# Splitting the final FFN item and the output transpose into column halves, and regrouping the second context split

A Trainium2 kernel in raw Bass, reviewed for correctness before it was run.

## The reference

~~~python
import numpy as np
import jax
import jax.numpy as jnp
def _softmax(x, axis=-1):
    return jax.nn.softmax(x, axis=axis)
def _gelu(x):
    return jax.nn.gelu(x, approximate=True)
def _silu(x):
    return jax.nn.silu(x)
def _sigmoid(x):
    return jax.nn.sigmoid(x)
def _layernorm(x, axis=-1, eps=1e-05):
    m = jnp.mean(x, axis=axis, keepdims=True)
    v = jnp.var(x, axis=axis, keepdims=True)
    return (x - m) / jnp.sqrt(v + eps)
def _scatter_add(tgt, idx, src, axis=0):
    return tgt.at[idx].add(src)
def _segment_sum(src, seg, n):
    return jax.ops.segment_sum(src, seg, n)
kernel_name = 'mk_xattn_ffn_d1_seqx_r8_5ab14e'
def setup_inputs(seed: int=0):
    np.random.seed(seed)
    _w = jnp.asarray
    def _rec_inputs():
        import jax
        import jax.numpy as jnp
        _rk = jax.random.key(seed)
        x = -0.000125 + 0.9999 * jax.random.normal(jax.random.fold_in(_rk, 1), (4, 256, 256), jnp.float32)
        _lenS = 256 - jax.random.randint(jax.random.fold_in(_rk, 7), (4,), 0, max(1, 256 // 4) + 1, jnp.int32)
        _lenS2 = 256 - jax.random.randint(jax.random.fold_in(_rk, 8), (4,), 0, max(1, 256 // 4) + 1, jnp.int32)
        itok_BxS_13_99985 = jax.random.randint(jax.random.fold_in(_rk, 11), (4, 256), 13, 99986, jnp.int32)
        _ctx_2048P = jax.random.normal(jax.random.fold_in(_rk, 12), (4, 16, 256), jnp.float32)
        _ctx_2048c = jax.random.dirichlet(jax.random.fold_in(_rk, 512), 0.3 * jnp.ones((16,), jnp.float32), (4, 256))
        _ctx_2048t = jnp.einsum('bsk,bkd->bsd', _ctx_2048c, _ctx_2048P)
        _ctx_2048t = _ctx_2048t * jax.lax.rsqrt(jnp.mean(jnp.square(_ctx_2048t)) + 1e-12) * 0.953939
        ctx_2048 = 6.82029e-06 + 0.0200006 * (_ctx_2048t + 0.3 * jax.random.normal(jax.random.fold_in(_rk, 612), (4, 256, 256), jnp.float32))
        return (x, itok_BxS_13_99985, ctx_2048)
    x, itok_BxS_13_99985, ctx_2048 = _rec_inputs()
    def _L0_xattn_setup():
        import jax, jax.numpy as jnp
        import numpy as np
        B, S, D = (4, 512, 256)
        E = 4
        F = 1024 // E
        VOCAB = 12500
        key = jax.random.key(seed)
        k1, k2, k3, k4, k5 = jax.random.split(key, 5)
        hidden_states = jax.random.normal(k1, (B, S, D), dtype=jnp.float32)
        token_ids = jax.random.randint(k2, (B, S), 0, VOCAB, dtype=jnp.int64)
        Wg = jax.random.normal(k3, (E, F, D), dtype=jnp.float32) * 0.02
        Wu = jax.random.normal(k4, (E, F, D), dtype=jnp.float32) * 0.02
        Wd = jax.random.normal(k5, (E, D, F), dtype=jnp.float32) * 0.02
        return {'hidden_states': hidden_states, 'token_ids': token_ids, 'Wg': Wg, 'Wu': Wu, 'Wd': Wd}
    _L0_xattn_all = _L0_xattn_setup()
    _L0_xattn_in = {k: v for k, v in _L0_xattn_all.items() if k in ()}
    del _L0_xattn_all
    def _L0_ffn_setup():
        import jax, jax.numpy as jnp
        import numpy as np
        BLOCK_SIZE = 32
        HIDDEN_SIZE = 256
        MLP_DIM = 2048
        NVFP4_LUT = jnp.array([0.0, 0.5, 1.0, 1.5, 2.0, 3.0, 4.0, 6.0, 0.0, -0.5, -1.0, -1.5, -2.0, -3.0, -4.0, -6.0], dtype=jnp.float32)
        def dequant_nvfp4(W_packed, scales, block=BLOCK_SIZE):
            N = W_packed.shape[0]
            low = W_packed & 15
            high = W_packed >> 4 & 15
            idx = jnp.stack([low, high], axis=-1).reshape(N, -1)
            vals = NVFP4_LUT[idx]
            K = vals.shape[1]
            vals = vals.reshape(N, K // block, block) * scales[:, :, None]
            return vals.reshape(N, K)
        key = jax.random.key(seed)
        ks = jax.random.split(key, 7)
        x = jax.random.normal(ks[0], (4, 32, HIDDEN_SIZE), dtype=jnp.float32)
        gate_W_packed = jax.random.randint(ks[1], (MLP_DIM, HIDDEN_SIZE // 2), 0, 32, dtype=jnp.int32)
        gate_scales = jax.random.uniform(ks[2], (MLP_DIM, HIDDEN_SIZE // BLOCK_SIZE), dtype=jnp.float32) * 0.1 + 0.001
        up_W_packed = jax.random.randint(ks[3], (MLP_DIM, HIDDEN_SIZE // 2), 0, 32, dtype=jnp.int32)
        up_scales = jax.random.uniform(ks[4], (MLP_DIM, HIDDEN_SIZE // BLOCK_SIZE), dtype=jnp.float32) * 0.1 + 0.001
        down_W_packed = jax.random.randint(ks[5], (HIDDEN_SIZE, MLP_DIM // 2), 0, 32, dtype=jnp.int32)
        down_scales = jax.random.uniform(ks[6], (HIDDEN_SIZE, MLP_DIM // BLOCK_SIZE), dtype=jnp.float32) * 0.1 + 0.001
        return {'x': x, 'gate_W_packed': gate_W_packed, 'gate_scales': gate_scales, 'up_W_packed': up_W_packed, 'up_scales': up_scales, 'down_W_packed': down_W_packed, 'down_scales': down_scales}
    _L0_ffn_all = _L0_ffn_setup()
    _L0_ffn_in = {k: v for k, v in _L0_ffn_all.items() if k in ('gate_W_packed', 'gate_scales', 'up_W_packed', 'up_scales', 'down_W_packed', 'down_scales')}
    del _L0_ffn_all
    return {'x': x, 'itok_BxS_13_99985': itok_BxS_13_99985, 'ctx_2048': ctx_2048, 'L0_ffn_gate_W_packed': _L0_ffn_in['gate_W_packed'], 'L0_ffn_gate_scales': _L0_ffn_in['gate_scales'], 'L0_ffn_up_W_packed': _L0_ffn_in['up_W_packed'], 'L0_ffn_up_scales': _L0_ffn_in['up_scales'], 'L0_ffn_down_W_packed': _L0_ffn_in['down_W_packed'], 'L0_ffn_down_scales': _L0_ffn_in['down_scales']}
def reference(x, itok_BxS_13_99985, ctx_2048, L0_ffn_gate_W_packed, L0_ffn_gate_scales, L0_ffn_up_W_packed, L0_ffn_up_scales, L0_ffn_down_W_packed, L0_ffn_down_scales):
    import jax
    import jax.numpy as jnp
    def _L0_xattn_ref(hidden_states, token_ids, Wg, Wu, Wd):
        import jax, jax.numpy as jnp
        import numpy as np
        B, S, D = (4, 512, 256)
        E = 4
        F = 1024 // E
        VOCAB = 12500
        tokens_per_expert = VOCAB // E
        tid = jnp.clip(token_ids, 0, VOCAB - 1)
        expert_ids = jnp.minimum(tid // tokens_per_expert, E - 1)
        out = jnp.zeros_like(hidden_states)
        for e in range(E):
            g = jax.nn.silu(jnp.einsum('bsd,fd->bsf', hidden_states, Wg[e]))
            u = jnp.einsum('bsd,fd->bsf', hidden_states, Wu[e])
            y = jnp.einsum('bsf,df->bsd', g * u, Wd[e])
            out = jnp.where((expert_ids == e)[..., None], y, out)
        return out
    def _L0_ffn_ref(x, gate_W_packed, gate_scales, up_W_packed, up_scales, down_W_packed, down_scales):
        import jax, jax.numpy as jnp
        import numpy as np
        BLOCK_SIZE = 32
        HIDDEN_SIZE = 256
        MLP_DIM = 2048
        NVFP4_LUT = jnp.array([0.0, 0.5, 1.0, 1.5, 2.0, 3.0, 4.0, 6.0, 0.0, -0.5, -1.0, -1.5, -2.0, -3.0, -4.0, -6.0], dtype=jnp.float32)
        def dequant_nvfp4(W_packed, scales, block=BLOCK_SIZE):
            N = W_packed.shape[0]
            low = W_packed & 15
            high = W_packed >> 4 & 15
            idx = jnp.stack([low, high], axis=-1).reshape(N, -1)
            vals = NVFP4_LUT[idx]
            K = vals.shape[1]
            vals = vals.reshape(N, K // block, block) * scales[:, :, None]
            return vals.reshape(N, K)
        B, S, H = x.shape
        xt = x.reshape(B * S, H)
        Wg = dequant_nvfp4(gate_W_packed, gate_scales)
        Wu = dequant_nvfp4(up_W_packed, up_scales)
        Wd = dequant_nvfp4(down_W_packed, down_scales)
        gate = jnp.einsum('th,nh->tn', xt, Wg)
        up = jnp.einsum('th,nh->tn', xt, Wu)
        gelu = jnp.tanh(0.7978845608028654 * (gate + 0.044715 * gate ** 3)) * gate * 0.5 + gate * 0.5
        inter = gelu * up
        out = jnp.einsum('tn,hn->th', inter, Wd)
        return out.reshape(B, S, H)
    x = x + _L0_xattn_ref(_layernorm(x, axis=-1), itok_BxS_13_99985, ctx_2048, ctx_2048, ctx_2048)
    x = x + _L0_ffn_ref(_layernorm(x, axis=-1), L0_ffn_gate_W_packed, L0_ffn_gate_scales, L0_ffn_up_W_packed, L0_ffn_up_scales, L0_ffn_down_W_packed, L0_ffn_down_scales)
    return x
_drawn_inputs = setup_inputs
def setup_inputs(seed=0):
    import zlib
    import numpy as np
    out = dict(_drawn_inputs(seed))
    spreads = {}
    factors = {}
    for name, (base, spread) in spreads.items():
        noise = np.random.default_rng([zlib.crc32(name.encode()), seed]).standard_normal(out[name].shape)
        drawn = base * np.exp(spread * noise) if base else spread * noise
        out[name] = jnp.asarray(drawn.astype(out[name].dtype))
    for name, factor in factors.items():
        out[name] = (out[name] * factor).astype(out[name].dtype)
    return out
~~~

## The kernel before

This version passed the check below.

~~~python
import concourse.bass as bass
from concourse import mybir
from contextlib import ExitStack
P = 128
TOKENS, D = 1024, 256
TT = TOKENS // P
KT = D // P
CHUNK = 512
CT = CHUNK // P
E = 4
EF = E * 256
QI = E * KT
EI = 2 * QI
PER_EXPERT = 12500 // E
EPS = 1e-5
WARM_UP = 10
N = 2048
NT = N // P
NPAIR = NT // 2
BLOCK = 32
FP4_SHIFT = 64.0
EARLY = 2
LATE = NPAIR - EARLY
H_AT = {6: 2, 7: 3, 15: 4, 16: 5}
W_AT = {8: 0, 9: 1, 12: 2, 13: 3}
STATS_AT = {2: (1, 0), 3: (1, 1), 10: (2, 0), 11: (2, 1)}
NORM_AT = {4: (1, 0), 5: (1, 1), 12: (2, 0), 13: (2, 1)}
MASK_AT = {4: 4, 5: 5, 6: 6, 7: 7}
DECODE_AT = {6: 0, 9: 1}
def xattn_ffn(nc, x, tok, ctx_w, gate_w, gate_s, up_w, up_s, down_w, down_s, out):
    fp32, f32r, bf16 = mybir.dt.float32, mybir.dt.float32r, mybir.dt.bfloat16
    i32, u16, fp8 = mybir.dt.int32, mybir.dt.uint16, mybir.dt.float8e4
    ALU, ACT = mybir.AluOpType, mybir.ActivationFunctionType
    ds = bass.ds
    stack = ExitStack()
    with stack:
        def sb(name, shape, dt):
            return stack.enter_context(nc.sbuf_tensor(name, shape, dt))
        def sem(name):
            return stack.enter_context(nc.semaphore(name))
        x_sb = sb("x_sb", [P, TT, D], fp32)
        ident = sb("ident", [P, P], fp32)
        neg_half = sb("neg_half", [P, TT], fp32)
        warm = sb("warm", [1, 2], fp32)
        stats = sb("stats", [P, TT, 6], fp32)
        mean_var = sb("mean_var", [P, TT, 2], fp32)
        var = sb("var", [P, TT], fp32)
        rstd = sb("rstd", [P, TT], fp32)
        ctx_sb = sb("ctx_sb", [P, TT * D], fp32)
        def all_masks(words):
            return words.bitcast(bf16).rearrange("p (j e t) -> p j e t", j=CT, e=E)
        d_pk = sb("d_pk", [P, KT * N // 2], i32)
        words = CT * E * P // 2
        small = d_pk[0:TT, words:]
        below = small[:, 0:2 * P].bitcast(fp32).rearrange("j (k t) -> j k t", k=2)
        mask_row = small[:, 2 * P:4 * P].bitcast(bf16).rearrange("j (e t) -> j e t", e=E)
        pick = small[:, 4 * P:8 * P].bitcast(bf16).rearrange("k (j t) -> k j t", j=TT)
        mask = (all_masks(d_pk[:, 0:words]), all_masks(ctx_sb[:, 0:words]))
        outT_sb = ctx_sb[:, 0:KT * CHUNK].rearrange("p (h t) -> p h t", h=KT)
        h_sb = sb("h_sb", [P, CT, D], fp32)
        cT_hi = sb("cT_hi", [P, KT, EF], f32r)
        cT_lo = sb("cT_lo", [P, KT, EF], f32r)
        hT_hi = sb("hT_hi", [P, KT, TOKENS], f32r)
        hT_lo = sb("hT_lo", [P, KT, TOKENS], f32r)
        act_sb = sb("act_sb", [P, 2, CHUNK], fp32)
        zeros = act_sb[:, 0, 0:CHUNK // 2].bitcast(bf16)
        prod_sb = [sb("prod0", [P, CHUNK], fp32), sb("prod1", [P, CHUNK], fp32), None]
        prod_hi = sb("prod_hi", [P, 3, CHUNK], f32r)
        prod_lo = sb("prod_lo", [P, 3, CHUNK], f32r)
        gu_pk = sb("gu_pk", [P, 2, NT * 128], i32)
        gu_sc = sb("gu_sc", [P, 2, NPAIR, 16], fp32)
        d_sc = sb("d_sc", [P, KT * N // BLOCK], fp32)
        d_scx = sb("d_scx", [P, KT, 128], fp32)
        code_hi = sb("code_hi", [P, 512], u16)
        code_lh = sb("code_lh", [P, 512], u16)
        code_mag = sb("code_mag", [P, 512], u16)
        code_sgn = sb("code_sgn", [P, 512], u16)
        gu_code = sb("gu_code", [P, 512], u16)
        d_code = sb("d_code", [P, 256], u16)
        gu_nat = sb("gu_nat", [P, 2, 2, D], fp32)
        tok_sb = gu_nat[0:TT, 0, 0, 0:P].bitcast(i32)
        d_nat = sb("d_nat", [P, KT, 2, P], fp32)
        prod_sb[2] = d_nat[:, :, :, :].rearrange("p h i n -> p (h i n)")
        wgu_hi = sb("wgu_hi", [P, 2, KT, N], f32r)
        wgu_lo = sb("wgu_lo", [P, 2, KT, N], f32r)
        wd_hi = sb("wd_hi", [P, NT * D], f32r)
        wd_lo = sb("wd_lo", [P, NT * D], f32r)
        bank = [stack.enter_context(nc.psum_tensor(f"bank{b}", [P, 512], fp32)) for b in range(8)]
        ps_z = bank[0:2]
        ps_y = (bank[4:6], bank[2:4])
        ps_gate, ps_up, ps_o = (bank[0], bank[2]), (bank[1], bank[3]), bank[4:6]
        ps_h, ps_w = bank[6], bank[7]
        ps_mask = bank[4:6] + bank[2:4] + bank[2:4] * 2
        ps_out = (bank[6], bank[7])
        s_tok = sem("s_tok")
        s_x, s_ctx = [sem("s_x0"), sem("s_x1"), sem("s_x2")], [sem("s_ctx0"), sem("s_ctx1")]
        s_gusc, s_dsc = sem("s_gusc"), sem("s_dsc")
        s_gupk, s_dpk = [sem("s_gupk0"), sem("s_gupk1")], sem("s_dpk")
        s_out = [sem(f"s_out{n}") for n in range(4)]
        warm_ok = sem("warm_ok")
        pick_ok, ident_ok, pow_ok = sem("pick_ok"), sem("ident_ok"), sem("pow_ok")
        scales_ok = sem("scales_ok")
        mask_step, mask_rows = sem("mask_step"), sem("mask_rows")
        mask_ps, mask_ok = sem("mask_ps"), sem("mask_ok")
        ln_step = sem("ln_step")
        var_ready = sem("var_ready")
        rstd_ready = sem("rstd_ready")
        cT_ps, cT_hi_ok, cT_lo_ok = sem("cT_ps"), sem("cT_hi_ok"), sem("cT_lo_ok")
        h_ready = sem("h_ready")
        h_ps, h_hi_ok, h_lo_ok = sem("h_ps"), sem("h_hi_ok"), sem("h_lo_ok")
        z_ready = sem("z_ready")
        silu_ready = sem("silu_ready")
        a_ready = sem("a_ready")
        am_ready = sem("am_ready")
        a_hi_ok, a_lo_ok = sem("a_hi_ok"), sem("a_lo_ok")
        y_done = sem("y_done")
        x1_ready = sem("x1_ready")
        gu_step, d_step = sem("gu_step"), sem("d_step")
        gu_codes, d_codes = sem("gu_codes"), sem("d_codes")
        gu_nat_ok, d_nat_ok = sem("gu_nat_ok"), sem("d_nat_ok")
        w_ps, w_hi_ok, w_lo_ok = sem("w_ps"), sem("w_hi_ok"), sem("w_lo_ok")
        gate_ready, up_ready = sem("gate_ready"), sem("up_ready")
        gelu_ready = sem("gelu_ready")
        inter_ready = sem("inter_ready")
        i_hi_ok, i_lo_ok = sem("i_hi_ok"), sem("i_lo_ok")
        o_ready = sem("o_ready")
        outT_ok = sem("outT_ok")
        out_ps = sem("out_ps")
        res_ready = sem("res_ready")
        def piece_gu_late(t, m):
            return 2 * EARLY + 3 * t + 1 + m
        def piece_d_early(t):
            return 2 * EARLY + 3 * t
        def piece_d_late(t):
            return 2 * EARLY + 2 * LATE + t
        def piece_d(t):
            return piece_d_early(t) if t < LATE else piece_d_late(t)
        def h_bank(piece):
            return ps_w if piece in (1, 3) else ps_h
        def gu_bank(m, piece):
            return ps_h if m == 1 and piece >= 2 * EARLY else ps_w
        def finished(batch, half):
            t0 = CT * (batch % 2)
            return slice(2 * half, 2 * half + 2) if batch == 0 else slice(t0, t0 + CT)
        x_v = x.rearrange("(j p) d -> p j d", p=P)
        out_v = out.rearrange("(j p) d -> p j d", p=P)
        chunk_cols = [slice(c * CHUNK, (c + 1) * CHUNK) for c in range(2)]
        block = stack.enter_context(nc.Block())
        @block.sync
        def _(sp):
            ctx_v = ctx_w.rearrange("(b p) c -> p b c", p=P)
            ctx_blocks = ctx_sb[:, :].rearrange("p (b c) -> p b c", b=TT)
            for half in range(2):
                tiles = slice(2 * half, 2 * half + 2)
                sp.dma_start(x_sb[:, tiles, :], x_v[:, tiles, :]).then_inc(s_x[half], 16)
            sp.dma_start(tok_sb[:, :], tok.rearrange("(j p) -> j p", p=P)).then_inc(s_tok, 16)
            for half in range(2):
                blocks = slice(CT * half, CT * half + CT)
                sp.dma_start(ctx_blocks[:, blocks, :], ctx_v[:, blocks, :]).then_inc(s_ctx[half], 16)
            sp.dma_start(x_sb[:, CT:TT, :], x_v[:, CT:TT, :]).then_inc(s_x[2], 16)
            for m, s in enumerate((gate_s, up_s)):
                sp.dma_start(gu_sc[:, m, :, :],
                             s.rearrange("(p g i) b -> p g (i b)", g=NPAIR, i=2)).then_inc(s_gusc, 16)
            sp.dma_start(d_sc[:, :].rearrange("p (h b) -> p h b", h=KT),
                         down_s.rearrange("(h p) b -> p h b", p=P)).then_inc(s_dsc, 16)
            for part in range(2):
                cols = slice(part * N // 2, (part + 1) * N // 2)
                for m, w in enumerate((gate_w, up_w)):
                    sp.dma_start(gu_pk[:, m, cols],
                                 w.rearrange("(p i) c -> p (i c)", i=NT)[:, cols]).then_inc(s_gupk[part], 16)
            sp.wait_ge(mask_ok, TT)
            sp.wait_ge(am_ready, QI)
            sp.dma_start(d_pk[:, :].rearrange("p (h c) -> p h c", h=KT),
                         down_w.rearrange("(h p) c -> p h c", p=P)).then_inc(s_dpk, 16)
            for n in range(4):
                sp.wait_ge(res_ready, n + 1)
                sp.dma_start(out_v[:, 2 * n:2 * n + 2, :], x_sb[:, 2 * n:2 * n + 2, :]).then_inc(s_out[n], 16)
            for n in range(4):
                sp.wait_ge(s_out[n], 16)
        @block.gpsimd
        def _(pool):
            nc.gpsimd.memset(zeros[:, :], 0.0).then_inc(warm_ok, 1)
            nc.gpsimd.memset(pick[:, :, :], 0.0).then_inc(pick_ok, 1)
            nc.gpsimd.memset(ident[:, :], 0.0).then_inc(ident_ok, 1)
            nc.gpsimd.memset(neg_half[:, :], -0.5).then_inc(pow_ok, 1)
            pool.wait_ge(pick_ok, 1)
            nc.gpsimd.affine_select(out=pick[:, :, :], in_=pick[:, :, :], compare_op=ALU.not_equal, fill=1.0,
                                    base=0, pattern=[[-1, TT], [0, P]], channel_multiplier=1).then_inc(pick_ok, 1)
            pool.wait_ge(ident_ok, 1)
            nc.gpsimd.affine_select(out=ident[:, :], in_=ident[:, :], compare_op=ALU.not_equal, fill=1.0,
                                    base=0, pattern=[[-1, P]], channel_multiplier=1).then_inc(ident_ok, 1)
            pool.wait_ge(pow_ok, 1)
            def inv_std(batch, half=1):
                pool.wait_ge(var_ready, half + 1 if batch == 0 else batch + 2)
                t = finished(batch, half)
                nc.gpsimd.tensor_tensor(rstd[:, t], var[:, t], neg_half[:, t], ALU.pow).then_inc(rstd_ready, 1)
            def masked(n):
                c, e = n // QI, n % QI // KT
                pool.wait_ge(a_ready, n + 1)
                if n % QI == 0:
                    pool.wait_ge(mask_ok, CT * (c + 1))
                item = prod_sb[n % 3][:, :].rearrange("p (j t) -> p j t", j=CT)
                nc.gpsimd.tensor_tensor(item, item, mask[c][:, :, e, :],
                                        ALU.mult).then_inc(am_ready, 1)
            def dequant_gu(g):
                pool.wait_ge(gu_codes, g + 1)
                for m in range(2):
                    nc.gpsimd.tensor_tensor(
                        gu_nat[:, m, :, :].rearrange("p i (b c) -> p (i b) c", c=BLOCK),
                        gu_code[:, 256 * m:256 * (m + 1)].bitcast(fp8).rearrange("p (b c) -> p b c", c=BLOCK),
                        gu_sc[:, m, g, :].unsqueeze(2).to_broadcast([P, 16, BLOCK]),
                        ALU.mult).then_inc(gu_nat_ok, 1)
            def dequant_d(g):
                pool.wait_ge(d_codes, g + 1)
                nc.gpsimd.tensor_tensor(
                    d_nat[:, :, :, :].rearrange("p h i q -> p h q i"),
                    d_code[:, :].bitcast(fp8).rearrange("p (h q i) -> p h q i", h=KT, i=2),
                    d_scx[:, :, :].unsqueeze(3).to_broadcast([P, KT, P, 2]),
                    ALU.mult).then_inc(d_nat_ok, 1)
            def lo_inter(n, u):
                pool.wait_ge(i_hi_ok, n + 1)
                nc.gpsimd.tensor_tensor(prod_lo[:, 1 - u, :], prod_sb[1 - u][:, :], prod_hi[:, 1 - u, :].bitcast(fp32),
                                        ALU.subtract).then_inc(i_lo_ok, 1)
            inv_std(0, 0)
            inv_std(0, 1)
            masked(0)
            masked(1)
            masked(2)
            pool.wait_ge(s_gusc, 32)
            nc.gpsimd.tensor_scalar(gu_sc[:, :, :, :].rearrange("p m g b -> p (m g b)"),
                                    gu_sc[:, :, :, :].rearrange("p m g b -> p (m g b)"),
                                    FP4_SHIFT, 1.0, ALU.mult, ALU.mult).then_inc(scales_ok, 1)
            pool.wait_ge(s_dsc, 16)
            nc.gpsimd.tensor_scalar(d_scx[:, :, :].rearrange("p h (b s) -> p (h b) s", s=2),
                                    d_sc[:, :].unsqueeze(2).to_broadcast([P, KT * N // BLOCK, 2]),
                                    FP4_SHIFT, 1.0, ALU.mult, ALU.mult).then_inc(scales_ok, 1)
            pool.wait_ge(scales_ok, 2)
            for n in range(3, EI):
                masked(n)
                if n in DECODE_AT:
                    dequant_gu(DECODE_AT[n])
                if n in (3, 11):
                    inv_std(n // QI + 1)
            dequant_d(0)
            for t in range(NPAIR):
                if t < LATE:
                    dequant_gu(t + EARLY)
                lo_inter(2 * t, 0)
                if t + 1 < NPAIR:
                    dequant_d(t + 1)
                lo_inter(2 * t + 1, 1)
                if t == 1:
                    inv_std(3)
            with pool.Fori(NPAIR, 2 * NPAIR) as t:
                for u in range(2):
                    lo_inter(2 * t + u, u)
        def products(psum, terms, first=True, last=True):
            n = 0
            for w_hi, w_lo, m_hi, m_lo in terms:
                for w, m in ((w_hi, m_hi), (w_hi, m_lo), (w_lo, m_hi)):
                    mm = nc.tensor.matmul(psum, w, m, start=first and n == 0,
                                          stop=last and n == 3 * len(terms) - 1, skip_group_check=True)
                    n += 1
            return mm
        @block.tensor
        def _(pe):
            def spread_mask(j):
                if j >= CT:
                    pe.wait_ge(mask_ok, j - 1)
                nc.tensor.matmul(ps_mask[j][:, :], pick[:, j, :], mask_row[:, :, :],
                                 start=True, stop=True).then_inc(mask_ps, 1)
            def transpose_h(piece, psum, taken=None):
                pe.wait_ge(h_ready, CT * (piece // 2 + 1))
                if taken is not None:
                    pe.wait_ge(h_lo_ok, taken)
                for j in range(CT):
                    mm = nc.tensor.transpose(psum[:, j * P:(j + 1) * P],
                                             h_sb[:, j, piece % 2 * P:(piece % 2 + 1) * P], ident[:, :])
                mm.then_inc(h_ps, 1)
            def transpose_gu(g, m, piece):
                psum = gu_bank(m, piece)
                if piece:
                    pe.wait_ge(w_lo_ok, piece - 1 if psum is ps_h else piece)
                pe.wait_ge(gu_nat_ok, 2 * g + m + 1)
                for kt in range(KT):
                    for i in range(2):
                        c = (2 * kt + i) * P
                        mm = nc.tensor.transpose(psum[:, c:c + P], gu_nat[:, m, i, kt * P:(kt + 1) * P],
                                                 ident[:, :])
                mm.then_inc(w_ps, 1)
            def transpose_d(g, piece):
                pe.wait_ge(w_lo_ok, piece - 1 if g and g <= LATE else piece)
                pe.wait_ge(d_nat_ok, g + 1)
                for i in range(2):
                    for hb in range(KT):
                        c = (2 * i + hb) * P
                        mm = nc.tensor.transpose(ps_w[:, c:c + P], d_nat[:, hb, i, :], ident[:, :])
                mm.then_inc(w_ps, 1)
            def expert_in(n):
                c, q = n // QI, n % QI
                if n >= 2:
                    pe.wait_ge(a_ready, n - 1)
                for kt in range(KT):
                    if n == QI:
                        pe.wait_ge(h_lo_ok, KT + kt + 1)
                    mm = products(ps_z[n % 2][:, :],
                                  [(cT_hi[:, kt, q * P:(q + 1) * P], cT_lo[:, kt, q * P:(q + 1) * P],
                                    hT_hi[:, kt, chunk_cols[c]], hT_lo[:, kt, chunk_cols[c]])],
                                  first=kt == 0, last=kt == KT - 1)
                mm.then_inc(z_ready, 1)
            def first_expert_in():
                def part(w, m, kt, start=False, stop=False):
                    return nc.tensor.matmul(ps_z[0][:, :], w[:, kt, 0:P], m[:, kt, chunk_cols[0]],
                                            start=start, stop=stop)
                for kt in range(KT):
                    pe.wait_ge(cT_lo_ok, kt + 1)
                    pe.wait_ge(h_hi_ok, kt + 1)
                    part(cT_hi, hT_hi, kt, start=kt == 0)
                    part(cT_lo, hT_hi, kt)
                for kt in range(KT):
                    pe.wait_ge(h_lo_ok, kt + 1)
                    mm = part(cT_hi, hT_lo, kt, stop=kt == KT - 1)
                mm.then_inc(z_ready, 1)
            def expert_out(n):
                c, e, f = n // QI, n % QI // KT, n % KT
                pe.wait_ge(a_lo_ok, n + 1)
                for j in range(CT):
                    cols = slice(j * P, (j + 1) * P)
                    mm = products(ps_y[c][j // 2][:, j % 2 * D:(j % 2 + 1) * D],
                                  [(prod_hi[:, n % 3, cols], prod_lo[:, n % 3, cols],
                                    cT_hi[:, f, e * D:(e + 1) * D], cT_lo[:, f, e * D:(e + 1) * D])],
                                  first=n % QI == 0 and j % 2 == 0, last=n % QI == QI - 1)
                mm.then_inc(y_done, 1)
            def gate_up(n):
                c, i = n // NT, n % NT
                for m, (psum, ready) in enumerate(((ps_gate, gate_ready), (ps_up, up_ready))):
                    products(psum[n % 2][:, :],
                             [(wgu_hi[:, m, kt, i * P:(i + 1) * P], wgu_lo[:, m, kt, i * P:(i + 1) * P],
                               hT_hi[:, kt, chunk_cols[c]], hT_lo[:, kt, chunk_cols[c]]) for kt in range(KT)]
                             ).then_inc(ready, 1)
            def down(n):
                i, u = n % NT, 1 - n % 2
                w = [slice(i * D + hb * P, i * D + (hb + 1) * P) for hb in range(KT)]
                pe.wait_ge(i_hi_ok, n + 1)
                for hb in range(KT):
                    nc.tensor.matmul(ps_o[hb][:, :], wd_hi[:, w[hb]], prod_hi[:, u, :], start=i == 0, stop=False)
                    nc.tensor.matmul(ps_o[hb][:, :], wd_lo[:, w[hb]], prod_hi[:, u, :], start=False, stop=False)
                pe.wait_ge(i_lo_ok, n + 1)
                for hb in range(KT):
                    mm = nc.tensor.matmul(ps_o[hb][:, :], wd_hi[:, w[hb]], prod_lo[:, u, :], start=False,
                                          stop=i == NT - 1)
                    if i == NT - 1:
                        mm.then_inc(o_ready, 1)
            def transpose_out(c):
                pe.wait_ge(outT_ok, KT * (c + 1))
                for pair in range(2):
                    for j in range(2):
                        for hb in range(KT):
                            t = (2 * pair + j) * P
                            mm = nc.tensor.transpose(ps_out[pair][:, (2 * j + hb) * P:(2 * j + hb + 1) * P],
                                                     outT_sb[:, hb, t:t + P], ident[:, :])
                    mm.then_inc(out_ps, 1)
            pe.wait_ge(warm_ok, 1)
            for n in range(WARM_UP):
                nc.tensor.matmul(bank[6][:, :], zeros[:, 0:P], zeros[:, :], start=True, stop=True)
            pe.wait_ge(ident_ok, 2)
            def transpose_c(half):
                pe.wait_ge(s_ctx[half], 16)
                for kt in range(KT):
                    for b in range(4):
                        r = (4 * half + b) * D + kt * P
                        mm = nc.tensor.transpose(bank[2 * half + kt][:, b * P:(b + 1) * P],
                                                 ctx_sb[:, r:r + P], ident[:, :])
                    mm.then_inc(cT_ps, 1)
            transpose_c(0)
            for j in range(CT):
                pe.wait_ge(h_ready, j + 1)
                for kt, psum in enumerate((ps_h, ps_w)):
                    mm = nc.tensor.transpose(psum[:, j * P:(j + 1) * P],
                                             h_sb[:, j, kt * P:(kt + 1) * P], ident[:, :])
                    if j == CT - 1:
                        mm.then_inc(h_ps, 1)
            first_expert_in()
            pe.wait_ge(pick_ok, 2)
            pe.wait_ge(mask_rows, 1)
            for j in range(CT):
                spread_mask(j)
            expert_in(1)
            for n in range(2, EI):
                if n == QI // 2:
                    pe.wait_ge(cT_lo_ok, 4)
                expert_in(n)
                if n == 2:
                    pe.wait_ge(mask_ok, CT)
                    transpose_c(1)
                if n in H_AT:
                    transpose_h(H_AT[n], h_bank(H_AT[n]), taken=H_AT[n] if H_AT[n] > 3 else 2)
                if n >= 3:
                    expert_out(n - 3)
                if n in MASK_AT:
                    if n == min(MASK_AT):
                        pe.wait_ge(cT_lo_ok, 4)
                    spread_mask(MASK_AT[n])
                if n in W_AT:
                    transpose_gu(W_AT[n] // 2, W_AT[n] % 2, W_AT[n])
            expert_out(EI - 3)
            expert_out(EI - 2)
            transpose_h(H_AT[EI], ps_h, taken=H_AT[EI])
            expert_out(EI - 1)
            pe.wait_ge(h_lo_ok, 6)
            pe.wait_ge(w_lo_ok, 2)
            pe.wait_ge(a_ready, EI)
            for t in range(NPAIR):
                if t > 0:
                    pe.wait_ge(w_lo_ok, 2 * (t + 1) if t < EARLY else piece_gu_late(t - EARLY, 1) + 1)
                gate_up(2 * t)
                transpose_d(t, piece_d(t))
                if t > 0:
                    down(2 * t - 1)
                if t == 0:
                    pe.wait_ge(x1_ready, 4)
                if t == NPAIR - 1:
                    transpose_h(6, ps_h)
                    pe.wait_ge(w_lo_ok, piece_d(t) + 1)
                    transpose_h(7, ps_w)
                gate_up(2 * t + 1)
                if t < LATE:
                    transpose_gu(t + EARLY, 0, piece_gu_late(t, 0))
                else:
                    pe.wait_ge(w_lo_ok, piece_d(t) + 1)
                down(2 * t)
                if t < LATE:
                    transpose_gu(t + EARLY, 1, piece_gu_late(t, 1))
            pe.wait_ge(h_lo_ok, 8)
            for n in range(NT, 2 * NT):
                gate_up(n)
                if n == NT + 1:
                    transpose_out(0)
                down(n - 1)
            down(2 * NT - 1)
            transpose_out(1)
        @block.scalar
        def _(act):
            def hi_part(dst, src):
                return nc.scalar.activation(dst, src, ACT.Copy)
            def take_mask(j):
                act.wait_ge(mask_ps, j + 1)
                nc.scalar.copy(mask[j // CT][:, j % CT, :, :].rearrange("p e t -> p (e t)"),
                               ps_mask[j][:, :]).then_inc(mask_ok, 1)
            def hi_h(piece, psum):
                act.wait_ge(h_ps, piece + 1)
                hi_part(hT_hi[:, piece % 2, chunk_cols[piece // 2 % 2]], psum[:, :]).then_inc(h_hi_ok, 1)
            def silu(n):
                act.wait_ge(z_ready, n + 1)
                nc.scalar.activation(act_sb[:, n % 2, :], ps_z[n % 2][:, :], ACT.Silu).then_inc(silu_ready, 1)
            def hi_a(n):
                act.wait_ge(am_ready, n + 1)
                if n >= 3:
                    act.wait_ge(y_done, n - 2)
                hi_part(prod_hi[:, n % 3, :], prod_sb[n % 3][:, :]).then_inc(a_hi_ok, 1)
            def hi_gu(g, m, piece, psum=ps_w):
                act.wait_ge(w_ps, piece + 1)
                hi_part(wgu_hi[:, m, :, ds(g * D, D)],
                        psum[:, :].rearrange("p (k n) -> p k n", k=KT)).then_inc(w_hi_ok, 1)
            def hi_d(g, piece):
                act.wait_ge(w_ps, piece + 1)
                hi_part(wd_hi[:, ds(g * 2 * D, 2 * D)], ps_w[:, :]).then_inc(w_hi_ok, 1)
            def gelu(n, u):
                act.wait_ge(gate_ready, n + 1)
                nc.scalar.activation(act_sb[:, u, :], ps_gate[u][:, :],
                                     ACT.Gelu_apprx_tanh).then_inc(gelu_ready, 1)
            def hi_inter(n, u):
                act.wait_ge(inter_ready, n + 1)
                hi_part(prod_hi[:, 1 - u, :], prod_sb[1 - u][:, :]).then_inc(i_hi_ok, 1)
            def take_out(c):
                act.wait_ge(o_ready, KT * c + 1)
                nc.scalar.copy(outT_sb[:, 0, :], ps_o[0][:, :]).then_inc(outT_ok, 1)
            act.wait_ge(pow_ok, 1)
            nc.scalar.activation(warm[:, 0:1], neg_half[0:1, 0:1], ACT.Silu)
            def hi_c(half, kt):
                act.wait_ge(cT_ps, 2 * half + kt + 1)
                hi_part(cT_hi[:, kt, half * 512:half * 512 + 512], bank[2 * half + kt][:, :]).then_inc(cT_hi_ok, 1)
            hi_c(0, 0)
            hi_c(0, 1)
            hi_h(0, ps_h)
            hi_h(1, ps_w)
            silu(0)
            for j in range(CT):
                take_mask(j)
            silu(1)
            hi_a(0)
            for n in range(2, EI):
                silu(n)
                if n in H_AT:
                    hi_h(H_AT[n], h_bank(H_AT[n]))
                if n == 2:
                    hi_c(1, 0)
                hi_a(n - 1)
                if n == 2:
                    hi_c(1, 1)
                if n in MASK_AT:
                    take_mask(MASK_AT[n])
                if n in W_AT:
                    hi_gu(W_AT[n] // 2, W_AT[n] % 2, W_AT[n])
            hi_a(EI - 1)
            hi_h(H_AT[EI], ps_h)
            nc.scalar.activation(warm[:, 1:2], neg_half[0:1, 0:1], ACT.Gelu_apprx_tanh)
            def chunk0_pair(t, early, last=False):
                gelu(2 * t, 0)
                hi_d(t, piece_d_early(t) if early else piece_d_late(t))
                hi_inter(2 * t, 0)
                if last:
                    hi_h(6, ps_h)
                    hi_h(7, ps_w)
                gelu(2 * t + 1, 1)
                if early:
                    hi_gu(t + EARLY, 0, piece_gu_late(t, 0))
                hi_inter(2 * t + 1, 1)
                if early:
                    hi_gu(t + EARLY, 1, piece_gu_late(t, 1), ps_h)
            with act.Fori(0, LATE) as t:
                chunk0_pair(t, True)
            with act.Fori(LATE, NPAIR - 1) as t:
                chunk0_pair(t, False)
            chunk0_pair(NPAIR - 1, False, last=True)
            gelu(NT, 0)
            hi_inter(NT, 0)
            take_out(0)
            gelu(NT + 1, 1)
            hi_inter(NT + 1, 1)
            with act.Fori(NPAIR + 1, 2 * NPAIR) as t:
                for u in range(2):
                    gelu(2 * t + u, u)
                    hi_inter(2 * t + u, u)
            take_out(1)
        @block.vector
        def _(dve):
            tt, ts, stt = nc.vector.tensor_tensor, nc.vector.tensor_scalar, nc.vector.scalar_tensor_tensor
            def lo_part(dst, src, hi):
                return tt(dst, src, hi.bitcast(fp32), ALU.subtract)
            def ln_stats(batch, half):
                t0, base = CT * (batch % 2), 8 * batch
                for j in range(t0 + 2 * half, t0 + 2 * half + 2):
                    nc.vector.bn_stats(stats[:, j, :], x_sb[:, j, :]).then_inc(ln_step, 1)
                dve.wait_ge(ln_step, base + 4 * half + 2)
                for j in range(t0 + 2 * half, t0 + 2 * half + 2):
                    nc.vector.bn_aggr(mean_var[:, j, :], stats[:, j, :]).then_inc(ln_step, 1)
                if batch == 0 or half == 1:
                    dve.wait_ge(ln_step, base + 4 * half + 4)
                    tiles = finished(batch, half)
                    ts(var[:, tiles], mean_var[:, tiles, 1], EPS, None, ALU.add).then_inc(var_ready, 1)
            def normalise(batch, half):
                dve.wait_ge(rstd_ready, half + 1 if batch == 0 else batch + 2)
                for k in (2 * half, 2 * half + 1):
                    j = CT * (batch % 2) + k
                    ts(h_sb[:, k, :], x_sb[:, j, :], mean_var[:, j, 0:1], rstd[:, j:j + 1],
                       ALU.subtract, ALU.mult).then_inc(h_ready, 1)
            def lo_h(piece, psum):
                dve.wait_ge(h_hi_ok, piece + 1)
                kt, cols = piece % 2, chunk_cols[piece // 2 % 2]
                lo_part(hT_lo[:, kt, cols], psum[:, :], hT_hi[:, kt, cols]).then_inc(h_lo_ok, 1)
            def gated(n):
                if n >= 3:
                    dve.wait_ge(a_lo_ok, n - 2)
                dve.wait_ge(silu_ready, n + 1)
                tt(prod_sb[n % 3][:, :], act_sb[:, n % 2, :], ps_z[n % 2][:, :], ALU.mult).then_inc(a_ready, 1)
            def lo_a(n):
                dve.wait_ge(a_hi_ok, n + 1)
                lo_part(prod_lo[:, n % 3, :], prod_sb[n % 3][:, :], prod_hi[:, n % 3, :]).then_inc(a_lo_ok, 1)
            def residual1(c, pair):
                dve.wait_ge(y_done, QI * (c + 1))
                tiles = slice(CT * c + 2 * pair, CT * c + 2 * pair + 2)
                tt(x_sb[:, tiles, :], x_sb[:, tiles, :],
                   ps_y[c][pair][:, :].rearrange("p (j d) -> p j d", j=2), ALU.add).then_inc(x1_ready, 1)
            def decode(pk, n, shape, out_code, step, done, g):
                def v(tensor):
                    return tensor[:, 0:n].rearrange(shape[0], **shape[1])
                nib_hi, nib = v(code_hi), v(code_lh)
                shl, land, lor = ALU.logical_shift_left, ALU.bitwise_and, ALU.bitwise_or
                ts(nib_hi, pk, 4, 0x0f00, shl, land).then_inc(step, 1)
                dve.wait_ge(step, 4 * g + 1)
                stt(nib, pk, 0x000f, nib_hi, land, lor).then_inc(step, 1)
                dve.wait_ge(step, 4 * g + 2)
                ts(code_mag[:, 0:n], code_lh[:, 0:n], 2, 0x1c1c, shl, land).then_inc(step, 1)
                ts(code_sgn[:, 0:n], code_lh[:, 0:n], 4, 0x8080, shl, land).then_inc(step, 1)
                dve.wait_ge(step, 4 * g + 4)
                tt(out_code, code_mag[:, 0:n], code_sgn[:, 0:n], lor).then_inc(done, 1)
            gu_half = gu_pk[:, :, :].bitcast(u16).rearrange("p m (g c two) -> p m g c two", g=NPAIR, two=2)
            d_half = d_pk[:, :].bitcast(u16).rearrange("p (h q g two) -> p h g q two", h=KT, g=NPAIR, two=2)
            def decode_gu(g):
                decode(gu_half[:, :, ds(g, 1), :, 0], 512, ("p (m o c) -> p m o c", dict(m=2, o=1)),
                       gu_code[:, :], gu_step, gu_codes, g)
            def decode_d(g):
                decode(d_half[:, :, ds(g, 1), :, 0], 256, ("p (h o q) -> p h o q", dict(h=KT, o=1)),
                       d_code[:, :], d_step, d_codes, g)
            def lo_gu(g, m, piece, psum=ps_w):
                dve.wait_ge(w_hi_ok, piece + 1)
                cols = ds(g * D, D)
                lo_part(wgu_lo[:, m, :, cols], psum[:, :].rearrange("p (k n) -> p k n", k=KT),
                        wgu_hi[:, m, :, cols]).then_inc(w_lo_ok, 1)
            def lo_d(g, piece):
                dve.wait_ge(w_hi_ok, piece + 1)
                cols = ds(g * 2 * D, 2 * D)
                lo_part(wd_lo[:, cols], ps_w[:, :], wd_hi[:, cols]).then_inc(w_lo_ok, 1)
            for half in range(2):
                dve.wait_ge(s_x[half], 16)
                ln_stats(0, half)
            dve.wait_ge(s_tok, 16)
            for k in range(2):
                ts(below[:, k, :], tok_sb[:, :], float((k + 2) * PER_EXPERT), None,
                   ALU.is_lt).then_inc(mask_step, 1)
            ts(mask_row[:, 0, :], tok_sb[:, :], float(PER_EXPERT), None, ALU.is_lt)
            ts(mask_row[:, 3, :], tok_sb[:, :], float(3 * PER_EXPERT), None, ALU.is_ge)
            normalise(0, 0)
            normalise(0, 1)
            def lo_c(half, kt):
                dve.wait_ge(cT_hi_ok, 2 * half + kt + 1)
                cols = slice(half * 512, half * 512 + 512)
                lo_part(cT_lo[:, kt, cols], bank[2 * half + kt][:, :], cT_hi[:, kt, cols]).then_inc(cT_lo_ok, 1)
            for kt in range(KT):
                lo_c(0, kt)
            for kt, psum in enumerate((ps_h, ps_w)):
                lo_h(kt, psum)
            dve.wait_ge(mask_step, 2)
            for k in range(2):
                op = stt(mask_row[:, k + 1, :], tok_sb[:, :], float((k + 1) * PER_EXPERT), below[:, k, :],
                         ALU.is_ge, ALU.mult)
            op.then_inc(mask_rows, 1)
            gated(0)
            dve.wait_ge(s_x[2], 16)
            dve.wait_ge(s_gupk[0], 32)
            for n in range(1, EI):
                gated(n)
                if n in H_AT:
                    lo_h(H_AT[n], h_bank(H_AT[n]))
                if n == 2:
                    lo_c(1, 0)
                lo_a(n - 1)
                if n == 2:
                    lo_c(1, 1)
                if n in W_AT:
                    lo_gu(W_AT[n] // 2, W_AT[n] % 2, W_AT[n])
                if n in DECODE_AT:
                    decode_gu(DECODE_AT[n])
                if n in (9, 10):
                    residual1(0, n - 9)
                if n == 10:
                    dve.wait_ge(x1_ready, 2)
                if n in STATS_AT:
                    ln_stats(*STATS_AT[n])
                if n in NORM_AT:
                    normalise(*NORM_AT[n])
            dve.wait_ge(s_dpk, 16)
            decode_d(0)
            lo_a(EI - 1)
            lo_h(H_AT[EI], ps_h)
            dve.wait_ge(s_gupk[1], 32)
            def multiply(n, u):
                dve.wait_ge(gelu_ready, n + 1)
                dve.wait_ge(up_ready, n + 1)
                tt(prod_sb[1 - u][:, :], act_sb[:, u, :], ps_up[u][:, :], ALU.mult).then_inc(inter_ready, 1)
            def chunk0_pair(t, early, first=False, last=False):
                if first:
                    residual1(1, 0)
                    residual1(1, 1)
                if early:
                    decode_gu(t + EARLY)
                multiply(2 * t, 0)
                lo_d(t, piece_d_early(t) if early else piece_d_late(t))
                if not last:
                    decode_d(t + 1)
                else:
                    lo_h(6, ps_h)
                    lo_h(7, ps_w)
                multiply(2 * t + 1, 1)
                if early:
                    lo_gu(t + EARLY, 0, piece_gu_late(t, 0))
                    lo_gu(t + EARLY, 1, piece_gu_late(t, 1), ps_h)
            chunk0_pair(0, True, first=True)
            dve.wait_ge(x1_ready, 4)
            ln_stats(3, 0)
            chunk0_pair(1, True)
            ln_stats(3, 1)
            chunk0_pair(2, True)
            normalise(3, 0)
            normalise(3, 1)
            with dve.Fori(3, LATE) as t:
                chunk0_pair(t, True)
            with dve.Fori(LATE, NPAIR - 1) as t:
                chunk0_pair(t, False)
            chunk0_pair(NPAIR - 1, False, last=True)
            def take_out(c):
                dve.wait_ge(o_ready, KT * c + 2)
                nc.vector.tensor_copy(outT_sb[:, 1, :], ps_o[1][:, :]).then_inc(outT_ok, 1)
            def residual2(c):
                for pair in range(2):
                    n = 2 * c + pair
                    tiles = slice(2 * n, 2 * n + 2)
                    dve.wait_ge(out_ps, n + 1)
                    tt(x_sb[:, tiles, :], x_sb[:, tiles, :],
                       ps_out[pair][:, :].rearrange("p (j h) -> p j h", j=2), ALU.add).then_inc(res_ready, 1)
            multiply(NT, 0)
            take_out(0)
            multiply(NT + 1, 1)
            residual2(0)
            with dve.Fori(NPAIR + 1, 2 * NPAIR) as t:
                for u in range(2):
                    multiply(2 * t + u, u)
            take_out(1)
            residual2(1)
_IN = [("x", (TOKENS, D), "float32"), ("itok_BxS_13_99985", (TOKENS,), "int32"), ("ctx_2048", (EF, D), "float32"),
       ("L0_ffn_gate_W_packed", (N, D // 2), "int32"), ("L0_ffn_gate_scales", (N, D // BLOCK), "float32"),
       ("L0_ffn_up_W_packed", (N, D // 2), "int32"), ("L0_ffn_up_scales", (N, D // BLOCK), "float32"),
       ("L0_ffn_down_W_packed", (D, N // 2), "int32"), ("L0_ffn_down_scales", (D, N // BLOCK), "float32")]
def kernel(**inputs):
    import numpy as np
    import concourse.bacc as bacc
    from concourse.bass_utils import run_bass_kernel_spmd
    nc = bacc.Bacc("TRN2", target_bir_lowering=False, num_devices=1)
    arrays, args = {}, []
    for name, shape, dtype in _IN:
        a = np.ascontiguousarray(inputs[name]).reshape(shape)
        arrays[f"in_{name}"] = a
        args.append(nc.dram_tensor(f"in_{name}", a.shape, mybir.dt.from_np(a.dtype), kind="ExternalInput").ap())
    args.append(nc.dram_tensor("out_x", (TOKENS, D), mybir.dt.float32, kind="ExternalOutput").ap())
    xattn_ffn(nc, *args)
    result = run_bass_kernel_spmd(nc, [arrays], core_ids=[0])
    return result.results[0]["out_x"].reshape(4, 256, 256)
~~~

## The change

The change shortens the tail of the kernel. The last FFN item (n = 31) is processed in two 256-column halves, so that VectorE's product, ScalarE's high part and TensorE's down projection overlap, and its low part moves from GpSimd to VectorE under a new semaphore `last_lo_ok`. The evacuation of the second chunk's output is halved too, so the first pair of output tiles can be transposed while the second half is still being copied. In the attention phase, both pieces of the second context half are split back to back before the pending expert item.

~~~diff
--- before.py
+++ after.py
@@ -122,8 +122,9 @@
         gate_ready, up_ready = sem("gate_ready"), sem("up_ready")
         gelu_ready = sem("gelu_ready")
         inter_ready = sem("inter_ready")
         i_hi_ok, i_lo_ok = sem("i_hi_ok"), sem("i_lo_ok")
+        last_lo_ok = sem("last_lo_ok")
         o_ready = sem("o_ready")
         outT_ok = sem("outT_ok")
         out_ps = sem("out_ps")
         res_ready = sem("res_ready")
@@ -250,11 +251,12 @@
                     dequant_d(t + 1)
                 lo_inter(2 * t + 1, 1)
                 if t == 1:
                     inv_std(3)
-            with pool.Fori(NPAIR, 2 * NPAIR) as t:
+            with pool.Fori(NPAIR, 2 * NPAIR - 1) as t:
                 for u in range(2):
                     lo_inter(2 * t + u, u)
+            lo_inter(2 * NT - 2, 0)
         def products(psum, terms, first=True, last=True):
             n = 0
             for w_hi, w_lo, m_hi, m_lo in terms:
                 for w, m in ((w_hi, m_hi), (w_hi, m_lo), (w_lo, m_hi)):
@@ -350,11 +352,24 @@
                     mm = nc.tensor.matmul(ps_o[hb][:, :], wd_hi[:, w[hb]], prod_lo[:, u, :], start=False,
                                           stop=i == NT - 1)
                     if i == NT - 1:
                         mm.then_inc(o_ready, 1)
+            def last_down():
+                halves = [slice(h * CHUNK // 2, (h + 1) * CHUNK // 2) for h in range(2)]
+                w = [slice((NT - 1) * D + hb * P, (NT - 1) * D + (hb + 1) * P) for hb in range(KT)]
+                for h, cols in enumerate(halves):
+                    pe.wait_ge(i_hi_ok, 2 * NT + h)
+                    for hb in range(KT):
+                        for wd in (wd_hi, wd_lo):
+                            nc.tensor.matmul(ps_o[hb][:, cols], wd[:, w[hb]], prod_hi[:, 0, cols],
+                                             start=False, stop=False)
+                pe.wait_ge(last_lo_ok, 2)
+                for hb in range(KT):
+                    nc.tensor.matmul(ps_o[hb][:, :], wd_hi[:, w[hb]], prod_lo[:, 0, :], start=False,
+                                     stop=True).then_inc(o_ready, 1)
             def transpose_out(c):
-                pe.wait_ge(outT_ok, KT * (c + 1))
                 for pair in range(2):
+                    pe.wait_ge(outT_ok, KT if c == 0 else KT + KT * (pair + 1))
                     for j in range(2):
                         for hb in range(KT):
                             t = (2 * pair + j) * P
                             mm = nc.tensor.transpose(ps_out[pair][:, (2 * j + hb) * P:(2 * j + hb + 1) * P],
@@ -436,9 +451,9 @@
                 gate_up(n)
                 if n == NT + 1:
                     transpose_out(0)
                 down(n - 1)
-            down(2 * NT - 1)
+            last_down()
             transpose_out(1)
         @block.scalar
         def _(act):
             def hi_part(dst, src):
@@ -471,11 +486,20 @@
                                      ACT.Gelu_apprx_tanh).then_inc(gelu_ready, 1)
             def hi_inter(n, u):
                 act.wait_ge(inter_ready, n + 1)
                 hi_part(prod_hi[:, 1 - u, :], prod_sb[1 - u][:, :]).then_inc(i_hi_ok, 1)
-            def take_out(c):
-                act.wait_ge(o_ready, KT * c + 1)
+            def take_out():
+                act.wait_ge(o_ready, 1)
                 nc.scalar.copy(outT_sb[:, 0, :], ps_o[0][:, :]).then_inc(outT_ok, 1)
+            def last_item():
+                halves = [slice(h * CHUNK // 2, (h + 1) * CHUNK // 2) for h in range(2)]
+                gelu(2 * NT - 1, 1)
+                for h, cols in enumerate(halves):
+                    act.wait_ge(inter_ready, 2 * NT + h)
+                    hi_part(prod_hi[:, 0, cols], prod_sb[0][:, cols]).then_inc(i_hi_ok, 1)
+                act.wait_ge(o_ready, KT + 1)
+                for cols in halves:
+                    nc.scalar.copy(outT_sb[:, 0, cols], ps_o[0][:, cols]).then_inc(outT_ok, 1)
             act.wait_ge(pow_ok, 1)
             nc.scalar.activation(warm[:, 0:1], neg_half[0:1, 0:1], ACT.Silu)
             def hi_c(half, kt):
                 act.wait_ge(cT_ps, 2 * half + kt + 1)
@@ -494,11 +518,10 @@
                 if n in H_AT:
                     hi_h(H_AT[n], h_bank(H_AT[n]))
                 if n == 2:
                     hi_c(1, 0)
+                    hi_c(1, 1)
                 hi_a(n - 1)
-                if n == 2:
-                    hi_c(1, 1)
                 if n in MASK_AT:
                     take_mask(MASK_AT[n])
                 if n in W_AT:
                     hi_gu(W_AT[n] // 2, W_AT[n] % 2, W_AT[n])
@@ -524,16 +547,18 @@
                 chunk0_pair(t, False)
             chunk0_pair(NPAIR - 1, False, last=True)
             gelu(NT, 0)
             hi_inter(NT, 0)
-            take_out(0)
+            take_out()
             gelu(NT + 1, 1)
             hi_inter(NT + 1, 1)
-            with act.Fori(NPAIR + 1, 2 * NPAIR) as t:
+            with act.Fori(NPAIR + 1, 2 * NPAIR - 1) as t:
                 for u in range(2):
                     gelu(2 * t + u, u)
                     hi_inter(2 * t + u, u)
-            take_out(1)
+            gelu(2 * NT - 2, 0)
+            hi_inter(2 * NT - 2, 0)
+            last_item()
         @block.vector
         def _(dve):
             tt, ts, stt = nc.vector.tensor_tensor, nc.vector.tensor_scalar, nc.vector.scalar_tensor_tensor
             def lo_part(dst, src, hi):
@@ -634,11 +659,10 @@
                 if n in H_AT:
                     lo_h(H_AT[n], h_bank(H_AT[n]))
                 if n == 2:
                     lo_c(1, 0)
+                    lo_c(1, 1)
                 lo_a(n - 1)
-                if n == 2:
-                    lo_c(1, 1)
                 if n in W_AT:
                     lo_gu(W_AT[n] // 2, W_AT[n] % 2, W_AT[n])
                 if n in DECODE_AT:
                     decode_gu(DECODE_AT[n])
@@ -688,26 +712,39 @@
                 chunk0_pair(t, True)
             with dve.Fori(LATE, NPAIR - 1) as t:
                 chunk0_pair(t, False)
             chunk0_pair(NPAIR - 1, False, last=True)
-            def take_out(c):
-                dve.wait_ge(o_ready, KT * c + 2)
+            def take_out():
+                dve.wait_ge(o_ready, 2)
                 nc.vector.tensor_copy(outT_sb[:, 1, :], ps_o[1][:, :]).then_inc(outT_ok, 1)
+            def last_item():
+                halves = [slice(h * CHUNK // 2, (h + 1) * CHUNK // 2) for h in range(2)]
+                dve.wait_ge(gelu_ready, 2 * NT)
+                dve.wait_ge(up_ready, 2 * NT)
+                for cols in halves:
+                    tt(prod_sb[0][:, cols], act_sb[:, 1, cols], ps_up[1][:, cols], ALU.mult).then_inc(inter_ready, 1)
+                for h, cols in enumerate(halves):
+                    dve.wait_ge(i_hi_ok, 2 * NT + h)
+                    lo_part(prod_lo[:, 0, cols], prod_sb[0][:, cols], prod_hi[:, 0, cols]).then_inc(last_lo_ok, 1)
+                dve.wait_ge(o_ready, KT + 2)
+                for cols in halves:
+                    nc.vector.tensor_copy(outT_sb[:, 1, cols], ps_o[1][:, cols]).then_inc(outT_ok, 1)
             def residual2(c):
                 for pair in range(2):
                     n = 2 * c + pair
                     tiles = slice(2 * n, 2 * n + 2)
                     dve.wait_ge(out_ps, n + 1)
                     tt(x_sb[:, tiles, :], x_sb[:, tiles, :],
                        ps_out[pair][:, :].rearrange("p (j h) -> p j h", j=2), ALU.add).then_inc(res_ready, 1)
             multiply(NT, 0)
-            take_out(0)
+            take_out()
             multiply(NT + 1, 1)
             residual2(0)
-            with dve.Fori(NPAIR + 1, 2 * NPAIR) as t:
+            with dve.Fori(NPAIR + 1, 2 * NPAIR - 1) as t:
                 for u in range(2):
                     multiply(2 * t + u, u)
-            take_out(1)
+            multiply(2 * NT - 2, 0)
+            last_item()
             residual2(1)
 _IN = [("x", (TOKENS, D), "float32"), ("itok_BxS_13_99985", (TOKENS,), "int32"), ("ctx_2048", (EF, D), "float32"),
        ("L0_ffn_gate_W_packed", (N, D // 2), "int32"), ("L0_ffn_gate_scales", (N, D // BLOCK), "float32"),
        ("L0_ffn_up_W_packed", (N, D // 2), "int32"), ("L0_ffn_up_scales", (N, D // BLOCK), "float32"),
~~~

## The check

The check is the build for the chip, then a run in the instruction-level simulator with its race detector on. The run must end, and the outputs must be finite and agree with the reference within bounds. The ways it can end:

A. it passes
B. a data race: two accesses to the same memory (SBUF, PSUM or DRAM) that nothing orders, a PSUM bank conflict among them
C. a semaphore race: a wait that different increments can meet, or an increment or clear that is not ordered with a wait and can change what the wait sees
D. deadlock or hang: instructions wait on each other for ever, whether the build finds the cycle, the simulator stops, or the run times out
E. NaN or inf turns up in an output or on the way
F. wrong values: finite, but they differ from the reference by more than the check allows
G. a read of memory that was never written or still holds another tile's data, or an access out of bounds
H. the build refuses the kernel: no space, an operand or instruction that the hardware rules do not allow, or a check of the builder such as low-precision accumulation
I. the chip stops the program with an error

## The review, before the run

**Context pieces moved.** At `n == 2` TensorE runs `expert_in(2)` (needs `a_ready` 1), waits `mask_ok` 4, then runs `transpose_c(1)`, which raises `cT_ps` to 3 and 4. None of this needs `hi_a(1)` or `lo_a(1)`. `hi_c(1, 1)` and `lo_c(1, 1)` can therefore go first on both engines without a cycle. `cT_lo_ok` still reaches 4 before `expert_in(4)` and `spread_mask(4)`. Safe.

**Loop bounds.** GpSimd's loop now covers n = 16..29 and is followed by `lo_inter(30, 0)`, so `i_lo_ok` ends at 31, which `down(30)` needs. ScalarE and VectorE loop over 18..29, then do 30, then `last_item`. Safe.

**Counts for item 31.**
- `inter_ready` stands at 31 after `multiply(30, 0)`; the halves make 32 and 33, and ScalarE waits `2 * NT + h` = 32, 33.
- `i_hi_ok` also runs 31, 32, 33; TensorE and VectorE wait 32, 33.
- `gelu_ready` and `up_ready` reach 32.
- `last_lo_ok` gets 2 from VectorE only, and TensorE waits 2.
- Each of these semaphores has one incrementing engine, so each count names one event.

**Buffer reuse.** `prod_sb[0]`, `prod_hi[:, 0]` and `prod_lo[:, 0]` were last used by item 29. TensorE runs `down(29)`, which waits `i_hi_ok` and `i_lo_ok` 30, before `gate_up(31)`. VectorE's wait for `up_ready` 32 therefore covers all earlier readers, including GpSimd. VectorE's read of its own `prod_sb[0]` is ordered through ScalarE's `i_hi_ok`. `act_sb[:, 1]` is covered through `gate_ready` 32. Safe.

**Accumulation.** `ps_o` is opened by `down(16)` over all 512 columns. The half-width matmuls use `start=False` and accumulate on set bits; the last full-width matmul closes the group. These omit `skip_group_check`, a small risk if the group check wants identical column ranges. `o_ready` is 2 after chunk 0 and then 3 and 4. ScalarE reads bank 4 after 3, VectorE bank 5 after 4. Safe.

**`outT_ok`, the least trusted place.** Before, each chunk added one increment from ScalarE and one from VectorE, and TensorE waited for the full total, 2 or 4. Every increment was needed, so two incrementing engines did no harm.

Now chunk 1 adds two from ScalarE (`outT_sb[:, 0, cols]`, each half) and two from VectorE (`outT_sb[:, 1, cols]`, each half), going from 2 to 6. TensorE waits `KT if c == 0 else KT + KT * (pair + 1)`: 4 before pair 0 and 6 before pair 1.

The value 4 is meant as "first half from both engines", but 2 + 2 from ScalarE alone also gives 4. ScalarE starts at `o_ready` 3, a matmul earlier than VectorE, which waits for 4. Nothing holds ScalarE's second copy back until VectorE's first copy is done. TensorE may then transpose `outT_sb[:, 1, 0:256]` before VectorE has written it, taking chunk 0's values.

The Trainium skill's VectorE page gives PSUM-to-SBUF costs of 172 + FD cycles on ScalarE and 120 + FD on VectorE. At 256 columns that is about 357 ns and 392 ns. ScalarE's second copy would end near 713 ns after `o_ready` 3. VectorE's first would end about 392 ns after `o_ready` 4, perhaps 605 ns on the same clock. The usual order is probably the intended one, so values likely come out right, but that is timing and not an order. A race detector should object to a wait that different increments can satisfy; if it judged only memory, it would report the unordered VectorE write and TensorE read. Separate semaphores per engine would close it.

**Other output hazards.** The wait for 6 needs all increments. Pair 0 reads columns 0:256 while the copies write 256:512, so there is no overlap. Banks 6 and 7 were read by `residual2(0)` before VectorE raised `last_lo_ok`. There is no deadlock, no change in arithmetic, and all operands are in range.

Chances: A 5%, B 17%, C 72%, D 1%, E 0.5%, F 1%, G 1%, H 2%, I 0.5%.

Forecast: C

## The result

The version failed with a semaphore race.

~~~text
SemaphoreRace: PE (I-1470) waits for semaphore $159 outT_ok >= 4, which can be met by Activation (I-1733) (incremented it to 3), Activation (I-1734) (incremented it to 4) and also by DVE (I-2231) (incremented it to 5), DVE (I-2232) (incremented it to 6): on hardware the wait may pass after either.
~~~

## The repair

A later version passed the same check. Against the failing version:

~~~diff
--- before.py
+++ after.py
@@ -125,7 +125,7 @@
         i_hi_ok, i_lo_ok = sem("i_hi_ok"), sem("i_lo_ok")
         last_lo_ok = sem("last_lo_ok")
         o_ready = sem("o_ready")
-        outT_ok = sem("outT_ok")
+        outT0_ok, outT1_ok = sem("outT0_ok"), sem("outT1_ok")
         out_ps = sem("out_ps")
         res_ready = sem("res_ready")
         def piece_gu_late(t, m):
@@ -368,7 +368,8 @@
                                      stop=True).then_inc(o_ready, 1)
             def transpose_out(c):
                 for pair in range(2):
-                    pe.wait_ge(outT_ok, KT if c == 0 else KT + KT * (pair + 1))
+                    pe.wait_ge(outT0_ok, 1 if c == 0 else pair + 2)
+                    pe.wait_ge(outT1_ok, 1 if c == 0 else pair + 2)
                     for j in range(2):
                         for hb in range(KT):
                             t = (2 * pair + j) * P
@@ -489,7 +490,7 @@
                 hi_part(prod_hi[:, 1 - u, :], prod_sb[1 - u][:, :]).then_inc(i_hi_ok, 1)
             def take_out():
                 act.wait_ge(o_ready, 1)
-                nc.scalar.copy(outT_sb[:, 0, :], ps_o[0][:, :]).then_inc(outT_ok, 1)
+                nc.scalar.copy(outT_sb[:, 0, :], ps_o[0][:, :]).then_inc(outT0_ok, 1)
             def last_item():
                 halves = [slice(h * CHUNK // 2, (h + 1) * CHUNK // 2) for h in range(2)]
                 gelu(2 * NT - 1, 1)
@@ -498,7 +499,7 @@
                     hi_part(prod_hi[:, 0, cols], prod_sb[0][:, cols]).then_inc(i_hi_ok, 1)
                 act.wait_ge(o_ready, KT + 1)
                 for cols in halves:
-                    nc.scalar.copy(outT_sb[:, 0, cols], ps_o[0][:, cols]).then_inc(outT_ok, 1)
+                    nc.scalar.copy(outT_sb[:, 0, cols], ps_o[0][:, cols]).then_inc(outT0_ok, 1)
             act.wait_ge(pow_ok, 1)
             nc.scalar.activation(warm[:, 0:1], neg_half[0:1, 0:1], ACT.Silu)
             def hi_c(half, kt):
@@ -715,7 +716,7 @@
             chunk0_pair(NPAIR - 1, False, last=True)
             def take_out():
                 dve.wait_ge(o_ready, 2)
-                nc.vector.tensor_copy(outT_sb[:, 1, :], ps_o[1][:, :]).then_inc(outT_ok, 1)
+                nc.vector.tensor_copy(outT_sb[:, 1, :], ps_o[1][:, :]).then_inc(outT1_ok, 1)
             def last_item():
                 halves = [slice(h * CHUNK // 2, (h + 1) * CHUNK // 2) for h in range(2)]
                 dve.wait_ge(gelu_ready, 2 * NT)
@@ -727,7 +728,7 @@
                     lo_part(prod_lo[:, 0, cols], prod_sb[0][:, cols], prod_hi[:, 0, cols]).then_inc(last_lo_ok, 1)
                 dve.wait_ge(o_ready, KT + 2)
                 for cols in halves:
-                    nc.vector.tensor_copy(outT_sb[:, 1, cols], ps_o[1][:, cols]).then_inc(outT_ok, 1)
+                    nc.vector.tensor_copy(outT_sb[:, 1, cols], ps_o[1][:, cols]).then_inc(outT1_ok, 1)
             def residual2(c):
                 for pair in range(2):
                     n = 2 * c + pair
~~~

## Why

**The fault.** Two engines increment `outT_ok`, and TensorE waits for a value partway through their increments. The wait is `pe.wait_ge(outT_ok, KT if c == 0 else KT + KT * (pair + 1))`, with `KT` = 2.

The increments can be counted by chunk:
- Chunk 0: ScalarE's `take_out()` adds 1 and VectorE's `take_out()` adds 1, so the count is 2. Chunk 1's copies cannot start earlier, because they wait for `o_ready` 3 and 4. TensorE raises those after `transpose_out(0)` in its own program.
- Chunk 1: ScalarE's `last_item()` copies two halves of `outT_sb[:, 0, cols]` and adds 2. VectorE's `last_item()` copies two halves of `outT_sb[:, 1, cols]` and adds 2. The count goes from 2 to 6.

In `transpose_out(1)` TensorE waits for 4 before pair 0 and for 6 before pair 1. Four is meant to stand for "the first half from each engine". The count cannot tell whose increments it holds: 2 + 2 from ScalarE alone also gives 4, and so does 2 + 2 from VectorE alone. ScalarE waits only for `o_ready` 3 and VectorE only for `o_ready` 4. Neither engine waits for the other between its two copies.

This is the case in the tool's message. The Activation instructions that take `outT_ok` to 3 and 4 are ScalarE's two half copies. The DVE instructions that take it to 5 and 6 are VectorE's. In the order the tool gives, 4 is reached before either of VectorE's copies has counted. The wait named is the one before pair 0 of chunk 1.

Pair 0 then transposes columns 0:256 of both `outT_sb[:, 0, :]` and `outT_sb[:, 1, :]`. Nothing orders VectorE's write of `outT_sb[:, 1, 0:256]` before that read. If the read comes first, it finds chunk 0's values, and `residual2(1)` adds them to features 128:256 of token tiles 4 and 5.

The earlier version used the same shared semaphore soundly. It waited only for 2 and 4, the full totals after each chunk, so every increment was needed. The wait for 6 in the failing version is sound for the same reason. Splitting the copies introduced the partial target of 4.

**The repair.** `outT_ok` becomes `outT0_ok`, raised only by ScalarE, and `outT1_ok`, raised only by VectorE. Each reaches 1 after chunk 0, 2 after the first half of chunk 1 and 3 after the second. TensorE waits on both for `1 if c == 0 else pair + 2`. An increment from a single engine's program order now names one event: `outT1_ok` at 2 means that VectorE's first half is in place.

This is a cure and not a silencing, because the missing order between VectorE's copy and TensorE's read is now there. Every hunk belongs to it: the declaration, the two waits and the four increments. There are no unrelated lines. The rest of the change stayed as it was: the halved item 31, `last_lo_ok`, the shorter loops and the moved `hi_c(1, 1)` and `lo_c(1, 1)`. The repaired version passed with all of it in place, so none of it fails this check.

**Not settled.** The run ended with this report, so it is not shown whether the outputs of the failing version would have differed from the reference. The message does not show whether the 3, 4, 5, 6 order is the order of simulated time or only the order in which the simulator took the increments.

## On a chip

Yes, it could: TensorE may pass the wait for 4 on ScalarE's two copies and transpose chunk 0's old values from `outT_sb[:, 1, 0:256]`, giving finite wrong results with no error raised. This rests on the code's counts and on the Trainium skill's architecture overview, which says that the engines run independently and synchronise only through semaphores; how often it would happen is not shown (not run on a chip).

## The review in hindsight

The review chose the right letter. The deciding step was to ask which engines raise `outT_ok` and to test the partial target: "2 + 2 from ScalarE alone also gives 4". It also contrasted this with the earlier version, where "Every increment was needed", and with the wait for 6, which is safe for the same reason. Its proposed cure, a semaphore per engine, is the repair.

One step went beyond what the code shows, without harm to the verdict. The review estimated copy times and concluded "The usual order is probably the intended one, so values likely come out right". The message counts both Activation increments, to 3 and 4, ahead of both DVE increments, to 5 and 6. If that is the order of simulated time, which the message does not show, it is the bad order and not the intended one. The estimate rested on cost formulas and an unshown offset between `o_ready` 3 and 4, and no wait in the code backs it.

The doubt over the half-width matmuls without `skip_group_check` is closed: those lines are unchanged in the version that passed.

## What to carry to other kernels

When work is split into pieces so that a consumer can start early, look again at every semaphore that more than one engine increments. A wait for the full total needs every increment, provided that no increment of a later round can arrive before the wait passes; a partial total is unsafe if a mix of increments that lacks a needed one can reach it. List the increments per engine and try to reach the target without one of the needed increments, first with one engine alone and then with mixes. If that works, give each engine its own semaphore and wait on each, and do not lean on estimated timing.
